# Rebalancing the kernel tail between the Scalar and Vector engines: output of the second-to-last expert and the final layernorm tiles

A Trainium2 kernel in raw Bass, reviewed for correctness before it was run.

## The reference

~~~python
import numpy as np
import jax
import jax.numpy as jnp
def _softmax(x, axis=-1):
    return jax.nn.softmax(x, axis=axis)
def _gelu(x):
    return jax.nn.gelu(x, approximate=True)
def _silu(x):
    return jax.nn.silu(x)
def _sigmoid(x):
    return jax.nn.sigmoid(x)
def _layernorm(x, axis=-1, eps=1e-05):
    m = jnp.mean(x, axis=axis, keepdims=True)
    v = jnp.var(x, axis=axis, keepdims=True)
    return (x - m) / jnp.sqrt(v + eps)
def _scatter_add(tgt, idx, src, axis=0):
    return tgt.at[idx].add(src)
def _segment_sum(src, seg, n):
    return jax.ops.segment_sum(src, seg, n)
kernel_name = 'mk_decoder_postln_d1_seqx_r4_52bafe'
def setup_inputs(seed: int=0):
    np.random.seed(seed)
    _w = jnp.asarray
    def _rec_inputs():
        import jax
        import jax.numpy as jnp
        _rk = jax.random.key(seed)
        x = -0.0002928 + 1 * jax.random.normal(jax.random.fold_in(_rk, 1), (2, 1024, 256), jnp.float32)
        _lenS = 1024 - jax.random.randint(jax.random.fold_in(_rk, 7), (2,), 0, max(1, 1024 // 4) + 1, jnp.int32)
        _lenS2 = 64 - jax.random.randint(jax.random.fold_in(_rk, 8), (2,), 0, max(1, 64 // 4) + 1, jnp.int32)
        _ctx_1024P = jax.random.normal(jax.random.fold_in(_rk, 11), (2, 16, 256), jnp.float32)
        _ctx_1024c = jax.random.dirichlet(jax.random.fold_in(_rk, 511), 0.3 * jnp.ones((16,), jnp.float32), (2, 64))
        _ctx_1024t = jnp.einsum('bsk,bkd->bsd', _ctx_1024c, _ctx_1024P)
        _ctx_1024t = _ctx_1024t * jax.lax.rsqrt(jnp.mean(jnp.square(_ctx_1024t)) + 1e-12) * 0.953939
        ctx_1024 = 4.13588e-05 + 0.999923 * (_ctx_1024t + 0.3 * jax.random.normal(jax.random.fold_in(_rk, 611), (2, 64, 256), jnp.float32))
        return (x, ctx_1024)
    x, ctx_1024 = _rec_inputs()
    def _L0_attn_setup():
        import jax, jax.numpy as jnp
        import numpy as np
        B, T, D_MODEL, D_STATE = (8, 512, 256, 64)
        key = jax.random.key(seed)
        ks = jax.random.split(key, 10)
        def lecun(k, shape):
            fan_in = shape[0]
            return jax.random.normal(k, shape, dtype=jnp.float32) / jnp.sqrt(jnp.float32(fan_in))
        return {'x': jax.random.normal(ks[0], (B, T, D_MODEL), dtype=jnp.float32), 'W_in': lecun(ks[1], (D_MODEL, D_STATE)), 'b_in': jnp.zeros((D_STATE,), dtype=jnp.float32), 'W_gate': lecun(ks[2], (D_MODEL, D_MODEL)), 'b_gate': jnp.zeros((D_MODEL,), dtype=jnp.float32), 'W_out': lecun(ks[3], (D_MODEL, D_MODEL)), 'b_out': jnp.zeros((D_MODEL,), dtype=jnp.float32), 'A': lecun(ks[4], (D_STATE, D_STATE)) * 0.1, 'Bm': lecun(ks[5], (D_STATE, D_STATE)), 'C': lecun(ks[6], (D_MODEL, D_STATE)), 'D': lecun(ks[7], (D_MODEL, D_STATE))}
    _L0_attn_all = _L0_attn_setup()
    _L0_attn_in = {k: v for k, v in _L0_attn_all.items() if k in ('W_in', 'b_in', 'W_gate', 'b_gate', 'W_out', 'b_out', 'A', 'Bm', 'C', 'D')}
    del _L0_attn_all
    def _L0_xattn_setup():
        import jax, jax.numpy as jnp
        import numpy as np
        import math
        EMBED_DIM = 256
        NUM_HEADS = 16
        D_K = EMBED_DIM // NUM_HEADS
        B, S_DEC, S_ENC = (4, 256, 512)
        key = jax.random.key(seed)
        ks = jax.random.split(key, 12)
        s = 1.0 / math.sqrt(EMBED_DIM)
        return {'Q_decoder': jax.random.normal(ks[0], (B, S_DEC, EMBED_DIM), jnp.float32), 'K_encoder': jax.random.normal(ks[1], (B, S_ENC, EMBED_DIM), jnp.float32), 'V_encoder': jax.random.normal(ks[2], (B, S_ENC, EMBED_DIM), jnp.float32), 'Wq': jax.random.normal(ks[3], (EMBED_DIM, EMBED_DIM), jnp.float32) * s, 'bq': jnp.zeros((EMBED_DIM,), jnp.float32), 'Wk': jax.random.normal(ks[4], (EMBED_DIM, EMBED_DIM), jnp.float32) * s, 'bk': jnp.zeros((EMBED_DIM,), jnp.float32), 'Wv': jax.random.normal(ks[5], (EMBED_DIM, EMBED_DIM), jnp.float32) * s, 'bv': jnp.zeros((EMBED_DIM,), jnp.float32), 'Wo': jax.random.normal(ks[6], (EMBED_DIM, EMBED_DIM), jnp.float32) * s, 'bo': jnp.zeros((EMBED_DIM,), jnp.float32)}
    _L0_xattn_all = _L0_xattn_setup()
    _L0_xattn_in = {k: v for k, v in _L0_xattn_all.items() if k in ('Wq', 'bq', 'Wk', 'bk', 'Wv', 'bv', 'Wo', 'bo')}
    del _L0_xattn_all
    def _L0_ffn_setup():
        import jax, jax.numpy as jnp
        import numpy as np
        B, S, H = (4, 512, 256)
        E = 8
        GS = 2
        NG = E // GS
        F = int(H * 4 * (2.0 / 3.0))
        key = jax.random.key(seed)
        ks = jax.random.split(key, 7)
        sc_h = 1.0 / np.sqrt(H)
        sc_f = 1.0 / np.sqrt(F)
        return {'x': jax.random.normal(ks[0], (B, S, H), dtype=jnp.float32), 'Wr': jax.random.normal(ks[1], (H, E), dtype=jnp.float32) * sc_h, 'br': jnp.zeros((E,), dtype=jnp.float32), 'W_up': jax.random.normal(ks[2], (NG, H, F), dtype=jnp.float32) * sc_h, 'b_up': jax.random.normal(ks[3], (NG, F), dtype=jnp.float32) * 0.01, 'W_down': jax.random.normal(ks[4], (E, F, H), dtype=jnp.float32) * sc_f, 'b_down': jax.random.normal(ks[5], (E, H), dtype=jnp.float32) * 0.01}
    _L0_ffn_all = _L0_ffn_setup()
    _L0_ffn_in = {k: v for k, v in _L0_ffn_all.items() if k in ('Wr', 'br', 'W_up', 'b_up', 'W_down', 'b_down')}
    del _L0_ffn_all
    return {'x': x, 'ctx_1024': ctx_1024, 'L0_attn_W_in': _L0_attn_in['W_in'], 'L0_attn_b_in': _L0_attn_in['b_in'], 'L0_attn_W_gate': _L0_attn_in['W_gate'], 'L0_attn_b_gate': _L0_attn_in['b_gate'], 'L0_attn_W_out': _L0_attn_in['W_out'], 'L0_attn_b_out': _L0_attn_in['b_out'], 'L0_attn_A': _L0_attn_in['A'], 'L0_attn_Bm': _L0_attn_in['Bm'], 'L0_attn_C': _L0_attn_in['C'], 'L0_attn_D': _L0_attn_in['D'], 'L0_xattn_Wq': _L0_xattn_in['Wq'], 'L0_xattn_bq': _L0_xattn_in['bq'], 'L0_xattn_Wk': _L0_xattn_in['Wk'], 'L0_xattn_bk': _L0_xattn_in['bk'], 'L0_xattn_Wv': _L0_xattn_in['Wv'], 'L0_xattn_bv': _L0_xattn_in['bv'], 'L0_xattn_Wo': _L0_xattn_in['Wo'], 'L0_xattn_bo': _L0_xattn_in['bo'], 'L0_ffn_Wr': _L0_ffn_in['Wr'], 'L0_ffn_br': _L0_ffn_in['br'], 'L0_ffn_W_up': _L0_ffn_in['W_up'], 'L0_ffn_b_up': _L0_ffn_in['b_up'], 'L0_ffn_W_down': _L0_ffn_in['W_down'], 'L0_ffn_b_down': _L0_ffn_in['b_down']}
def reference(x, ctx_1024, L0_attn_W_in, L0_attn_b_in, L0_attn_W_gate, L0_attn_b_gate, L0_attn_W_out, L0_attn_b_out, L0_attn_A, L0_attn_Bm, L0_attn_C, L0_attn_D, L0_xattn_Wq, L0_xattn_bq, L0_xattn_Wk, L0_xattn_bk, L0_xattn_Wv, L0_xattn_bv, L0_xattn_Wo, L0_xattn_bo, L0_ffn_Wr, L0_ffn_br, L0_ffn_W_up, L0_ffn_b_up, L0_ffn_W_down, L0_ffn_b_down):
    import jax
    import jax.numpy as jnp
    def _L0_attn_ref(x, W_in, b_in, W_gate, b_gate, W_out, b_out, A, Bm, C, D):
        import jax, jax.numpy as jnp
        import numpy as np
        B, T, D_MODEL, D_STATE = (8, 512, 256, 64)
        u = x @ W_in + b_in
        gate = jax.nn.sigmoid(x @ W_gate + b_gate)
        u_t_first = jnp.swapaxes(u, 0, 1)
        h0 = jnp.zeros((x.shape[0], A.shape[0]), dtype=x.dtype)
        def step(h, u_t):
            h = h @ A + u_t @ Bm
            return (h, h)
        _, hs = jax.lax.scan(step, h0, u_t_first)
        hs = jnp.swapaxes(hs, 0, 1)
        y = jnp.einsum('btn,dn->btd', hs, C) + jnp.einsum('btn,dn->btd', u, D)
        y = y * gate
        return y @ W_out + b_out
    def _L0_xattn_ref(Q_decoder, K_encoder, V_encoder, Wq, bq, Wk, bk, Wv, bv, Wo, bo):
        import jax, jax.numpy as jnp
        import numpy as np
        import math
        EMBED_DIM = 256
        NUM_HEADS = 16
        D_K = EMBED_DIM // NUM_HEADS
        B, S_DEC, S_ENC = (4, 256, 512)
        b, sd, d = Q_decoder.shape
        se = K_encoder.shape[1]
        Q = (Q_decoder @ Wq + bq).reshape(b, sd, NUM_HEADS, D_K).transpose(0, 2, 1, 3)
        K = (K_encoder @ Wk + bk).reshape(b, se, NUM_HEADS, D_K).transpose(0, 2, 1, 3)
        V = (V_encoder @ Wv + bv).reshape(b, se, NUM_HEADS, D_K).transpose(0, 2, 1, 3)
        scores = jnp.einsum('bhqd,bhkd->bhqk', Q, K) / math.sqrt(D_K)
        attn = jax.nn.softmax(scores, axis=-1)
        out = jnp.einsum('bhqk,bhkd->bhqd', attn, V)
        out = out.transpose(0, 2, 1, 3).reshape(b, sd, d)
        return out @ Wo + bo
    def _L0_ffn_ref(x, Wr, br, W_up, b_up, W_down, b_down):
        import jax, jax.numpy as jnp
        import numpy as np
        B, S, H = (4, 512, 256)
        E = 8
        GS = 2
        NG = E // GS
        F = int(H * 4 * (2.0 / 3.0))
        b, s, h = x.shape
        n_tok = b * s
        k = n_tok // E
        xf = x.reshape(n_tok, h)
        logits = xf @ Wr + br
        Sm = jax.nn.softmax(logits, axis=-1)
        G_t, idx_t = jax.lax.top_k(Sm.T, k)
        G = G_t.T
        idx = idx_t.T
        tokens = xf[idx]
        group = jnp.arange(E) // GS
        Wu = W_up[group]
        bu = b_up[group]
        mid = jax.nn.silu(jnp.einsum('keh,ehf->kef', tokens, Wu) + bu)
        out = jnp.einsum('kef,efh->keh', mid, W_down) + b_down
        y = jnp.zeros_like(xf).at[idx].add(G[..., None] * out)
        return y.reshape(b, s, h)
    x = _layernorm(x + _L0_attn_ref(x, L0_attn_W_in, L0_attn_b_in, L0_attn_W_gate, L0_attn_b_gate, L0_attn_W_out, L0_attn_b_out, L0_attn_A, L0_attn_Bm, L0_attn_C, L0_attn_D), axis=-1)
    x = _layernorm(x + _L0_xattn_ref(x, ctx_1024, ctx_1024, L0_xattn_Wq, L0_xattn_bq, L0_xattn_Wk, L0_xattn_bk, L0_xattn_Wv, L0_xattn_bv, L0_xattn_Wo, L0_xattn_bo), axis=-1)
    x = _layernorm(x + _L0_ffn_ref(x, L0_ffn_Wr, L0_ffn_br, L0_ffn_W_up, L0_ffn_b_up, L0_ffn_W_down, L0_ffn_b_down), axis=-1)
    return x
_drawn_inputs = setup_inputs
def setup_inputs(seed=0):
    import zlib
    import numpy as np
    out = dict(_drawn_inputs(seed))
    spreads = {'L0_attn_b_in': (0.0, 0.1),
     'L0_attn_b_gate': (0.0, 0.378),
     'L0_attn_b_out': (0.0, 0.1),
     'L0_xattn_bq': (0.0, 0.1),
     'L0_xattn_bk': (0.0, 2.0),
     'L0_xattn_bv': (0.0, 0.1),
     'L0_xattn_bo': (0.0, 0.1),
     'L0_ffn_br': (0.0, 0.1)}
    factors = {'L0_ffn_b_up': 25.417, 'L0_ffn_b_down': 8.0}
    for name, (base, spread) in spreads.items():
        noise = np.random.default_rng([zlib.crc32(name.encode()), seed]).standard_normal(out[name].shape)
        drawn = base * np.exp(spread * noise) if base else spread * noise
        out[name] = jnp.asarray(drawn.astype(out[name].dtype))
    for name, factor in factors.items():
        out[name] = (out[name] * factor).astype(out[name].dtype)
    return out
~~~

## The kernel before

This version passed the check below.

Parts that the change does not touch are left out, as marked.

~~~python
from contextlib import ExitStack
import concourse.bass as bass
from concourse import mybir
def decoder_block(
    nc, x, ctx, w_in, b_in, w_gate, b_gate, w_out, b_out, a_mat, b_mat, c_mat, d_mat,
    wq, bq, wk, bk, wv, bv, wo, bo, wr, br, w_up, b_up, w_down, b_down, out,
):
    F32, F32R, BF16 = mybir.dt.float32, mybir.dt.float32r, mybir.dt.bfloat16
    F16 = mybir.dt.float16
    I32, U32 = mybir.dt.int32, mybir.dt.uint32
    I16 = mybir.dt.int16
    ALU, ACT, AX = mybir.AluOpType, mybir.ActivationFunctionType, mybir.AxisListType
    B, T, D = x.shape
    P = 128
    KC = D // P
    TOK = B * T
    L = 8
    CH = T // L
    NT = TOK // P
    NB = 4
    BLK = TOK // NB
    TPB = BLK // P
    NS = w_in.shape[1]
    SE = ctx.shape[1]
    DK = 16
    HD = D // DK
    PR = HD // 2
    E = wr.shape[1]
    TOP = TOK // E
    NG = w_up.shape[0]
    GS = E // NG
    F = w_up.shape[2]
    FC = -(-F // P)
    FP = FC * P
    FR = F - (FC - 1) * P
    assert 3 * FR + 2 == P
    RW = D + E
    EPS = 1e-5
    SCALE = DK ** -0.5
    ROUNDS = 15
    HIGH_ROUNDS = 7
    STEP = [2.0 ** (28 - 2 * r) for r in range(ROUNDS)]
    UNIT = [2.0 ** 16 if r < HIGH_ROUNDS else 1.0 for r in range(ROUNDS)]
    KQ = 3 * 32
    FAR = 4096
    PAIR = 2
    PAIRS = E // PAIR
    PR_ROWS = 16 * PAIR
    LAG = {"z1": -5, "mx": 2, "nmt": 6, "sc": 7}
    LOW_BY_DVE = 2
    EARLY_ROWS = 3
    LAST_THIRD = (8, 10, 12)
    SECOND_LATER = 2
    SECOND_LAST = 6
    CENTRE_UNIT = -4
    TURN_UNIT = 5
    THROUGH_UNIT = 6
    LOGITS_LATER, TURN_LATER = 2, 3
    BIASED_AT = {18: 0, 23: 1}
    HALF = TPB // 2 * P
    HALVES = 2 * NB
    SUMS_AT = {TPB * n + 11: n for n in range(NB)}
# ... lines 63 to 68 left out
    RAW_UNIT = NT + LAG["sc"]
    UNITS = range(LAG["z1"], max(Z2_AT) + 1)
    LEVELS = [1 << k for k in range(7)]
    SOFTMAX_AT = (slice(0, NT - TPB), slice(NT - TPB, NT))
    es = ExitStack()
    with es:
        def dram(name, shape):
            return nc.dram_tensor(name, shape, F32, kind="Internal").ap()
# ... lines 77 to 142 left out
        LGT = place("LGT", [P, P], F32)
# ... lines 144 to 151 left out
        X = place("X", [P, NT, RW], F32)
# ... lines 153 to 155 left out
        XH = place("XH", [P, NB, KC, BLK], F32R)
        XL = place("XL", [P, NB, KC, BLK], F32R)
        QH = place("QH", [P, 2, KC, BLK], F32R, offset_of["XH"])
        QL = place("QL", [P, 2, KC, BLK], F32R, offset_of["XL"])
        HU = place("HU", [P, TOK], F32)
        NMT = place("NMT", [P, 2, BLK], F32R, offset_of["HU"])
# ... lines 162 to 164 left out
        G = place("G", [P, NB, KC, BLK], F32)
        QS = place("QS", [P, 2, PR, BLK], F32R)
        PT0 = place("PT0", [P, PR, BLK], F32)
        PT = [PT0, PT1]
        WIN = [place(n, [P, KC, P], F32R) for n in ("WINH", "WINL")]
        WG = [place(n, [P, KC, D], F32R) for n in ("WGH", "WGL")]
        WOUT = place("WOUT", [P, KC, D], F32)
        WQ = place("WQ", [P, KC, D], F32)
        WO = place("WO", [P, KC, RW], F32)
        W1 = place("W1", [P, D], F32)
        KS = place("KS", [P, PR, B, P], F32R)
        KM = place("KM", [P, B, KC, HD // KC, SE], F32R)
        VB = place("VB", [P, B, PR, 2, DK], F32)
        SUMW = place("SUMW", [P, PR * 34], F32)
        ATT = place("ATT", [P, 4, KC, HALF], F32)
        PW = place("PW", [NS, L + 1, NS], F32, offset_of["ATT"])
        PB = place("PB", [NS, 6, NS], F32, end_of["PW"])
        TW = place("TW", [NS, 9, NS], F32)
        HS = place("HS", [NS, B, CH + 1], F32)
        NMF = place("NMF", [P, TPB, HD], F32)
        NMS = place("NMS", [P, 2, TPB, PR, 2, 2], F32R)
        REC = place("REC", [P, 2, P], F32, offset_of["W1"])
        assert end_of["REC"] <= end_of["W1"]
        SEL = place("SEL", [32, PR, P], F32R)
        SPREAD = place("SPREAD", [P, TPB, KC, P], F32, offset_of["SEL"])
        assert end_of["SPREAD"] <= end_of["SEL"]
        VAL = place("VAL", [P, 2, KC, HALF], F32, end_of["NMT"])
# ... lines 192 to 224 left out
        WUR = place("WUR", [P, 2, KC, FP], F32)
        WDR = place("WDR", [P, 2, FC, D], F32)
        XG = place("XG", [P, NT, RW], F32)
        assert end_of["WDR"] <= offset_of["X1_2"]
        FTH = place("FTH", [P, 4, KC, TOP], F32R, offset_of["X"])
        FTL = place("FTL", [P, 4, KC, TOP], F32R, end_of["FTH"])
        ML = place("ML", [P, 4, FC, TOP], F32R)
        MH = place("MH", [P, 4, FC, TOP], F32R)
        OHH = place("OHH", [P, PAIRS, NT, 16, PAIR], F16, offset_of["MH"] + 2 * FC * TOP * 4)
        OHL = place("OHL", [P, PAIRS, NT, 16, PAIR], F16, end_of["OHH"])
        OHT = place("OHT", [P, PAIRS, NT, 16, PAIR], F16, end_of["OHL"])
        token_b = place("token_b", [P, NT, PR_ROWS], F16, offset_of["MH"] + FC * TOP * 4)
        assert end_of["OHT"] <= end_of["MH"]
        WUH = place("WUH", [P, 2, KC, FP], F32R)
        WUL = place("WUL", [P, 2, KC, FP], F32R)
        WDH = place("WDH", [P, 3, FC, D], F32R)
        WDL = place("WDL", [P, 3, FC, D], F32R)
        OUT = place("OUT", [P, 4, D], F32)
        Y = place("Y", [P, NT, D], F32)
        ROWS = [place("ROWS0", [P, TOK], F32R, offset_of["WUR"]), place("ROWS1", [P, TOK], F32R)]
        row_id = place("row_id", [P, TOK], I32, offset_of["Y"])
        own_row = place("own_row", [P, 2], F32)
        OUTH = place("OUTH", [P, 2, D], F32R, end_of["ROWS0"])
        OUTL = place("OUTL", [P, 2, D], F32R, end_of["OUTH"])
        BY_PE = 4
        assert end_of["OUTL"] <= end_of["WUR"]
        LAST_GROUPS = ((0, 4), (4, 4), (8, 4), (12, 2), (14, 2))
        LAST_BY_ACT = 3
        top[0] = offset_of["ML"]
        bits = place("bits", [P, 2, P], I32)
        HV = place("HV", [P, P], F32)
        LV = place("LV", [P, P], F32)
# ... lines 257 to 277 left out
        bank = [es.enter_context(nc.psum_tensor(f"bank{k}", [P, 512], F32)) for k in range(8)]
# ... lines 279 to 282 left out
        def sem(name):
            return es.enter_context(nc.semaphore(name))
# ... lines 285 to 303 left out
        POWERS = [1 << k for k in range(9)]
# ... lines 305 to 318 left out
        CARRY_GATES = {0: [(0, 0)], 1: [(0, 1)], 4: [(1, 0)], 5: [(1, 1)], 6: [(2, 0)]}
        TABLES_AT = {11: (0, 1), 12: (3,), 18: (2,), 23: (8, 9)}
        TABLES_FIRST = {19: (4, 5), 20: (6, 7)}
        GATE_UNITS = {-1: (4, 5), 2: (6,), 3: (7,)}
        GATE_BANKS = (2, 3, 5, 4, 2, 3, 4, 5)
        Y_BANKS = ((2, 3), (2, 3), (4, 5), (4, 5))
        Q_BANK = 1
        POWER_AT = {j: POWERS[4 + j] for j in range(L // 2)}
        POWER_LAST = 0
# ... lines 328 to 331 left out
        KT_AT = {0: 0, 1: 1}
        V_LEVEL = 2
# ... lines 334 to 346 left out
        Y_UNIT = {2: 1, 3: 5}
# ... lines 348 to 405 left out
        FPAIRS = FC // 2
# ... lines 407 to 418 left out
        UP_BANKS = (0, 1, 2, 7)
# ... lines 420 to 438 left out
        def wait_moved(eng, name):
            k, u = turn_of[name]
            eng.wait_ge(moved[k], u + 1)
        def wait_up_low(eng, g):
            eng.wait_ge(*((wu_lo_pool, 1) if g == 0 else (wu_lo_dve, g)))
# ... lines 444 to 454 left out
        def sem_moved(name):
            return moved[turn_of[name][0]]
        def added(t):
            q, i = divmod(t, 2)
            return Y[:, t, :] if q < BY_PE else bank_of(("sum", q))[:, i * D:(i + 1) * D]
# ... lines 460 to 475 left out
        KS_IN = 16 * 3 * (PR // KC)
# ... lines 477 to 508 left out
        def chain(eng, s):
            count = [0]
            def link(ins):
                count[0] += 1
                ins.then_inc(s, 1)
                eng.wait_ge(s, count[0])
            return link
        block = es.enter_context(nc.Block())
# ... lines 517 to 519 left out
        def _(sp):
# ... lines 521 to 616 left out
            sp.wait_ge(routed_made, 1)
            for b in range(B):
                sp.dma_start(by_tiles(routed)[:, b], X[:, NT // B * b:NT // B * (b + 1), :]).then_inc(routed_out, 16)
            load_down(2)
            for g in range(2, NG):
                load_up(g)
                load_down(2 * g - 1)
                load_down(2 * g)
            load_down(E - 1)
            for e in range(E - 1):
                sp.wait_ge(scattered[e], 32)
            ys = summed.rearrange("(p i) d -> p i d", p=P)
            for q in (0, 1, 2, 4, 3, 5, 6, 7):
                sp.dma_start(Y[:, 2 * q:2 * q + 2, :], ys[:, 2 * q:2 * q + 2, :]).then_inc(y_in[q], 16)
            os_ = out.rearrange("b t d -> (b t) d").rearrange("(p i) d -> p i d", p=P)
            by_act = LAST_GROUPS[LAST_BY_ACT][0]
            for q in range(NT // 2):
                if 2 * q + 2 == by_act:
                    continue
                if 2 * q < by_act:
                    sp.wait_ge(ln3_out, 2 * q + 2)
                else:
                    sp.wait_ge(ln3_out_dve, 2 * q + 2 - by_act)
                sp.dma_start(os_[:, 2 * q:2 * q + 2, :], Y[:, 2 * q:2 * q + 2, :]).then_inc(y_out, 16)
            sp.wait_ge(y_out, 8 * NT)
            sp.wait_ge(summed_out, 16 * B)
            sp.wait_ge(routed_out, 16 * B)
        @block.gpsimd
        def _(pool):
            link = chain(pool, pool_step)
            pool.memset(win_s[:, :, 0:NS], 0.0).then_inc(win_zero, 1)
            pool.wait_ge(win_zero, 1)
            pool.memset(ones_b[:], 1.0).then_inc(ones_made, 1)
            link(pool.memset(ident[:], 0.0))
            pool.affine_select(out=ident[:], in_=ident[:], compare_op=ALU.not_equal, fill=1.0,
                               base=0, pattern=[[-1, P]], channel_multiplier=1).then_inc(ident_made, 1)
            pool.wait_ge(ident_made, 1)
            link(pool.memset(mx_s[NS:P, 0:NS], 0.0))
            pool.tensor_copy(mx_s[NS:P, NS:P], ident[NS:P, NS:P]).then_inc(mx_made, 1)
            pool.wait_ge(mx_made, 1)
            link(pool.memset(HU[0:NS, :].rearrange("p (b i c) -> p b i c", b=B, i=L)[:, :, 0, :], 0.0))
            pool.memset(HS[:, :, 0:1], 0.0).then_inc(starts_zero, 1)
            pool.wait_ge(starts_zero, 1)
            link(pool.memset(neg_half[:], -0.5))
# ... lines 661 to 715 left out
            for c in range(KC):
                wait_moved(pool, ("kt", c))
                for b in range(B):
                    pool.tensor_tensor(
                        KM[:, b, c], kt_s[:, c, b * SE:(b + 1) * SE].unsqueeze(1).to_broadcast([P, HD // KC, SE]),
                        mask_hi3[:].unsqueeze(2).to_broadcast([P, HD // KC, SE]), ALU.mult).then_inc(km_made, 1)
            scaled = [0]
            pool.wait_ge(km_made, 4)
            pool.wait_ge(kh_made, 1)
            pool.tensor_tensor(kl_s[:], kf_s[:], kh_s[:].bitcast(F32), ALU.subtract).then_inc(kl_made, 1)
            pool.wait_ge(kl_made, 1)
            pool.wait_ge(sel_in, 16 * B)
            link(pool.memset(SPREAD[:], 0.0))
            for i in range(TPB):
# ... lines 730 to 732 left out
                last.then_inc(spread_made, 1)
            def scale(k, width=1, shifted=True):
                at = slice(k, k + width)
                pool.wait_ge(ln_var, k + width)
                link(pool.tensor_scalar(var_eps[:, at].unsqueeze(2), mean_var[:, at, 1:2], EPS, None, ALU.add))
                pool.tensor_tensor(rstd[:, at], var_eps[:, at], neg_half[:, 0:width], ALU.pow).then_inc(ln_pool, 1)
                scaled[0] += 1
                pool.wait_ge(ln_pool, scaled[0])
                if shifted:
                    pool.tensor_scalar(shift[:, k:k + 1], mean_var[:, k, 0:1], rstd[:, k:k + 1], -1.0,
                                       ALU.mult, ALU.mult).then_inc(ln_scale, 1)
            def second_normalise(t):
                k = norm_at[2, t]
                pool.tensor_scalar(X[:, t, 0:D], X[:, t, 0:D], mean_var[:, k, 0:1], rstd[:, k:k + 1],
                                   ALU.subtract, ALU.mult).then_inc(ln2_out, 1)
            for g in UNITS:
                n = block_of(g, "x1t")
# ... lines 750 to 773 left out
            def down_low(e):
                pool.wait_ge(wd_hi, e + 1)
                if e >= 3:
                    wait_filled(pool, ("dn", e - 3, 1))
                last = WDR[:, e % 2, FC - 1]
                pool.tensor_scalar(last, last, stack_low[:, 1:2], None, ALU.mult).then_inc(wd_masked, 1)
                pool.tensor_tensor(WDL[:, e % 3, 0:FC - 1], WDR[:, e % 2, 0:FC - 1],
                                   WDH[:, e % 3, 0:FC - 1].bitcast(F32), ALU.subtract)
# ... lines 782 to 798 left out
            for e in range(E - 1):
                if e:
                    pool.wait_ge(scattered[e - 1], 32)
                for h in range(2):
                    wait_moved(pool, ("dn", e, h))
                    pool.indirect_dma_start(
                        summed, bass.IndirectOffsetOnAxis(ap=idx[:, 2 * e + h:2 * e + h + 1].bitcast(U32), axis=0),
                        OUT[:, (2 * e + h) % 4, :], None, compute_op=ALU.add).then_inc(scattered[e], 16)
        @block.scalar
        def _(act):
# ... lines 809 to 816 left out
            def whole(w, src, arrived):
                act.wait_ge(arrived, 16)
                act.activation(w[0][:], src[:], ACT.Copy).then_inc(w_hi, 1)
            whole(WIN, win_s, win_in)
            def x_high(n):
                for c in range(KC):
                    wait_filled(act, ("xt", n, c))
                    act.activation(XH[:, n, c], bank_of(("xt", n, c))[:], ACT.Copy).then_inc(xh_made, 1)
            x_high(0)
            for n in range(NB):
# ... lines 827 to 834 left out
                wait_filled(act, ("tw", m))
                act.activation(TW[:, n + 1, :], bank[5][0:NS, 0:NS], ACT.Copy).then_inc(moved[5], 1)
                if n == 1:
                    whole(WG, wg_s, wg_in)
# ... lines 839 to 861 left out
            for k in range(len(LEVELS)):
# ... lines 863 to 865 left out
                if k == 2:
                    wait_filled(act, "w1")
                    act.activation(W1[:], bank[3][:, 0:D], ACT.Copy).then_inc(moved[3], 1)
                if k in KT_AT:
                    c = KT_AT[k]
                    wait_filled(act, ("kt", c))
                    act.activation(kt_s[:, c], bank[c][:, 0:B * SE], ACT.Identity, bias=bk_c[:, c:c + 1])\
                        .then_inc(moved[c], 1)
                if k == 2:
                    wait_moved(act, ("kt", 0))
# ... lines 876 to 880 left out
                if k == 3:
                    act.wait_ge(kf_made, 2)
                    act.activation(kh_s[:], kf_s[:], ACT.Copy).then_inc(kh_made, 1)
            wait_moved(act, ("carry", len(LEVELS) - 1))
            act.activation(HU[0:NS, :].rearrange("p (b i c) -> p b i c", b=B, i=L)[:, :, 0, :], HS[:, :, 0:CH],
                           ACT.Copy).then_inc(h_start, 1)
            gate_out(2)
            gate_out(3)
            def normalise(which, t):
                k = norm_at[which, t]
                act.wait_ge(*((ln_scale, t + 1) if which == 1 else (ln3_shift, t // 4 + 1)))
                r = Y[:, t, :] if which == 3 else X[:, t, 0:D]
                act.activation(r, added(t) if which == 3 else r, ACT.Identity, bias=shift[:, k:k + 1], scale=rstd[:, k:k + 1])\
                    .then_inc(ln1_out if which == 1 else ln3_out, 1)
            def exps(m, j):
                if j == 0 and m == 0:
# ... lines 897 to 910 left out
            def down_high(e, part=None):
                if part in (None, 0):
                    act.wait_ge(wd_in[e % 2], 80 * (e // 2 + 1))
                    if e >= 3:
                        wait_filled(act, ("dn", e - 3, 1))
                for p, (f, n) in enumerate(((0, 2), (2, 2), (4, 1)) if part is not None else ((0, FC - 1),)):
                    if part in (None, p):
                        act.activation(WDH[:, e % 3, f:f + n], WDR[:, e % 2, f:f + n], ACT.Copy)
                if part in (None, 3):
                    act.activation(WDH[:, e % 3, FC - 1], WDR[:, e % 2, FC - 1], ACT.Identity,
                                   bias=stack_one[:, 1:2], scale=stack_sign[:, 1:2]).then_inc(wd_hi, 1)
            def up_high(g, part=None, half=None):
                if part in (None, 0) and half in (None, 0):
# ... lines 924 to 928 left out
                if part is None:
                    act.activation(WUH[:, g % 2], WUR[:, g % 2], ACT.Copy).then_inc(wu_hi, 1)
                else:
                    at = slice(0, FP) if half is None else slice(half * FP // 2, (half + 1) * FP // 2)
# ... lines 933 to 938 left out
            for g in UNITS:
                n = block_of(g, "x1t")
                if n is not None:
                    for c in range(KC):
                        wait_filled(act, ("x1t", n, c))
                        if n >= 2:
                            wait_filled(act, ("gate", 2 * n))
                            wait_filled(act, ("gate", 2 * n + 1))
                        act.activation(X1[n][:, c], bank[c][:], ACT.Copy).then_inc(moved[c], 1)
                if live(g - 1, "z1"):
                    normalise(1, g - 1 - LAG["z1"])
# ... lines 950 to 954 left out
                for half in range(2):
# ... lines 956 to 958 left out
                    if half == 0 and block_of(g, "nmt") is not None:
# ... lines 960 to 967 left out
                        elif n >= 2:
                            wait_filled(act, ("sc", n - 2, 1))
                        act.activation(QS[KQ:P, n % 2, 0, :], bank[0][0:32, :], ACT.Copy).then_inc(qm_made, 1)
                        act.activation(NMT[0:32, n % 2, :], bank[0][0:32, :], ACT.Copy).then_inc(moved[0], 1)
                        wait_moved(act, ("nmt", n))
                        act.activation(QS[KQ:P, n % 2, 1, :], NMT[0:32, n % 2, :].bitcast(F32), ACT.Copy)\
# ... lines 974 to 987 left out
                if n is not None:
                    wait_filled(act, ("lg", n))
                    if n == 0:
                        act.activation(bo_through[:], bank_of(("lg", n))[:, P:P + E], ACT.Copy).then_inc(bo_out, 1)
                    else:
                        wait_filled(act, ("lgt", n - 1))
                    act.activation(LGT[:], bank_of(("lg", n))[:, 0:P], ACT.Copy).then_inc(sem_moved(("lg", n)), 1)
                if g == TURN_UNIT:
                    wait_filled(act, "wot")
                    act.activation(wot_s[:].rearrange("p c n -> p (c n)"), bank_of("wot")[:], ACT.Copy).then_inc(sem_moved("wot"), 1)
                if g == THROUGH_UNIT:
                    wait_filled(act, "wrw")
                    act.activation(WO[:, :, D:RW], bank_of("wrw")[:, 0:KC * E].rearrange("p (c e) -> p c e", c=KC),
                                   ACT.Copy).then_inc(sem_moved("wrw"), 1)
            up_high(0, 0, 0)
            up_high(0, 0, 1)
# ... lines 1004 to 1007 left out
            act.wait_ge(s2_made, 1)
            act.activation(X[:, :, D:RW], S2[:], ACT.Copy).then_inc(routed_made, 1)
            up_high(0, 1, 1)
            def tokens_spread():
# ... lines 1012 to 1033 left out
            def middle_high(e, p):
# ... lines 1035 to 1043 left out
                if e >= 4 and p == 0:
                    wait_filled(act, ("dn", e - 4, 1))
                act.wait_ge(mid_made, FPAIRS * e + p + 1)
                if p < FPAIRS - 1:
                    act.activation(MH[:, e % 4, 2 * p:2 * p + 2], mid, ACT.Copy).then_inc(mh_made, 1)
                else:
                    act.activation(MH[:, e % 4, FC - 2], mid[:, 0], ACT.Copy)
                    act.activation(MH[:, e % 4, FC - 1], mid[:, 1], ACT.Identity, bias=stack_one[:, 0:1],
                                   scale=stack_sign[:, 0:1]).then_inc(mh_made, 1)
            for step in expert_steps:
                e = step[1]
                if step[0] == "gt":
                    if e == 0:
                        wait_filled(act, "first_rows")
                        act.activation(FTH[:, 0, :, 0:P], bank_of("first_rows")[:, 0:TOP].rearrange("p (c n) -> p c n", c=KC),
                                       ACT.Copy).then_inc(fth_made, 1)
                    wait_filled(act, step)
                    if e >= 4:
                        wait_filled(act, ("up", e - 4, FPAIRS - 1))
                    got = bank_of(step)[:, :].rearrange("p (c n) -> p c n", c=KC)
                    at = slice(P if e == 0 else 0, TOP)
                    act.activation(FTH[:, e % 4, :, at], got[:, :, at], ACT.Copy).then_inc(fth_made, 1)
                if step[0] == "up":
                    middle_high(*step[1:])
                    if step[2] == 0 and 3 <= e + 1 < E:
                        down_high(e + 1)
                    if step[2] == 1 and e % GS == 0 and 2 <= e // GS + 1 < NG:
                        up_high(e // GS + 1)
            for h in range(2):
                wait_filled(act, ("dn", E - 1, h))
                act.activation(OUTH[:, h], bank[3 + h][:, 0:D], ACT.Copy, scale=XG[:, NT - 2 + h, D + E - 1:D + E])\
                    .then_inc(outh_made, 1)
            act.activation(warm[:], half_mask[:, 0:1], ACT.Sqrt)
            def root(group):
                t0, count = LAST_GROUPS[group]
                at = slice(2 * NT + t0, 2 * NT + t0 + count)
                act.wait_ge(ln_var, 2 * NT + t0 + count)
                act.activation(var_eps[:, at].unsqueeze(2), mean_var[:, at, 1:2], ACT.Sqrt, bias=eps_c[:, 0:1])\
                    .then_inc(ln3_root, 1)
            def normalise_group(group):
                t0, count = LAST_GROUPS[group]
                for t in range(t0, t0 + count):
                    normalise(3, t)
            root(0)
            normalise_group(0)
            root(1)
            normalise_group(1)
            root(2)
            for t in range(*LAST_THIRD[:2]):
                normalise(3, t)
            root(3)
            root(4)
            for t in range(*LAST_THIRD[1:]):
                normalise(3, t)
            q = LAST_GROUPS[LAST_BY_ACT][0] // 2 - 1
            act.wait_ge(ln3_out, 2 * q + 2)
            act.dma_start(out.rearrange("b t d -> (b t) d").rearrange("(p i) d -> p i d", p=P)[:, 2 * q:2 * q + 2, :],
                          Y[:, 2 * q:2 * q + 2, :]).then_inc(y_out, 16)
        @block.tensor
        def _(pe):
            order = [0] * 8
            def turn(name):
                k, u = turn_of[name]
                assert order[k] == u, name
                order[k] += 1
                if u:
                    pe.wait_ge(moved[k], u)
                return bank[k]
            def split_matmuls(o, pairs):
                last, n = None, 0
                for (ah, al), (bh, bl) in pairs:
                    for a, b in ((ah, bh), (ah, bl), (al, bh)):
                        last = pe.matmul(o, a, b, start=(n == 0), stop=(n == 3 * len(pairs) - 1))
                        n += 1
                return last
            def both(w, *at):
                return tuple(x[at] for x in w)
            def keep_busy(b, n):
                for _ in range(n):
                    pe.matmul(bank[b][:, :], ones_b[:], ones_b[:].unsqueeze(1).to_broadcast([P, 4, P]),
                              start=True, stop=True)
            ALLP = slice(None)
            def power(m):
# ... lines 1127 to 1135 left out
                if m == 1:
                    pe.matmul(o[:, 0:NS], mx_s[0:NS, :], rhs, start=True, stop=True).then_inc(filled[4], 1)
                else:
                    pe.matmul(o[0:NS, 0:width * NS], TW[:, l, :], rhs, start=True, stop=True).then_inc(filled[4], 1)
                if m < 256:
                    o = turn(("tw", m))
                    pe.matmul(o[0:NS, 0:NS], own, TW[:, l, :], start=True, stop=True).then_inc(filled[5], 1)
            def x_transposed(n):
                pe.wait_ge(x_in[n], 16)
# ... lines 1145 to 1180 left out
            def output_weight():
                o = turn("w1")
                wait_moved(pe, "cd")
                pe.wait_ge(mx_made, 1)
                pe.matmul(o[:, 0:D], mx_s[:], cdt_s[:], start=True, stop=True).then_inc(filled[3], 1)
            hu4 = HU[:].rearrange("p (b i c) -> p b i c", b=B, i=L)
            for n in range(NB):
# ... lines 1188 to 1606 left out
        def _(dve):
# ... lines 1608 to 1801 left out
            LATE = NT - TPB
# ... lines 1803 to 1902 left out
            for r in range(ROUNDS):
# ... lines 1904 to 1910 left out
                if r == 0:
                    dve.tensor_scalar(bits[:, 1], found, 0xFFFF, None, ALU.bitwise_and).then_inc(moved[0], 1)
                if r == 1:
                    wait_moved(dve, "st")
# ... lines 1915 to 1925 left out
                dve.scalar_tensor_tensor(junk_n[:], bank_of(name)[:, 0:3], TOP - 0.5, steps[:, r, 0:3], ALU.is_ge,
                                         ALU.mult, accum_out=back[:, r:r + 1]).then_inc(sem_moved(name), 1)
            wait_moved(dve, ("tot", ROUNDS - 1))
            link(dve.tensor_scalar(low_end[:], back[:, ROUNDS - 1:ROUNDS], low_part[:, 0:1], -1.0, ALU.add, ALU.mult))
# ... lines 1930 to 1936 left out
            dve.tensor_tensor(gt[:], probs, limit, ALU.is_gt)
            dve.tensor_tensor(ge[:], probs, limit, ALU.is_ge).then_inc(moved[3], 1)
            wait_moved(dve, "thr")
            dve.tensor_tensor(eq[:], ge[:], gt[:], ALU.subtract).then_inc(equal_in, 1)
            dve.tensor_tensor_scan(flat(cig), flat(reset_g), flat(gt), 0.0, ALU.mult, ALU.add).then_inc(above_in, 1)
            dve.wait_ge(equal_in, 1)
            dve.tensor_tensor_scan(flat(cie), flat(reset_e), flat(eq), 0.0, ALU.mult, ALU.add).then_inc(equal_in, 1)
            wait_filled(dve, "pg")
            dve.tensor_scalar(flat(slot_g), bank[4][:, 0:P], FAR - 1.0, None, ALU.add).then_inc(moved[4], 1)
            wait_filled(dve, "pe")
            wait_moved(dve, "pg")
            dve.scalar_tensor_tensor(slot[:].rearrange("p t e -> p e t"), bank[5][:, 0:P].rearrange("p (e t) -> p e t", e=E),
                                     FAR - 1.0, slot_g[:], ALU.add, ALU.min).then_inc(moved[5], 1)
            wait_moved(dve, "pe")
            dve.tensor_scalar(digits[:, 1], slot[:], 15, None, ALU.bitwise_and).then_inc(digits_made, 1)
# ... lines 1952 to 1963 left out
            def numbered(k):
# ... lines 1965 to 1967 left out
                dve.tensor_tensor(OHT[:, k].rearrange("p t s e -> p (t s e)"), OHL[:, k].rearrange("p t s e -> p (t s e)"),
                                  token_b[:].rearrange("p t s -> p (t s)"), ALU.mult).then_inc(onehot_made, 1)
            def by_slot(k):
                rows = slice(0, PR_ROWS)
# ... lines 1972 to 1993 left out
            def experts_out(e):
                for h in range(2):
                    s = 2 * e + h
                    wait_filled(dve, ("dn", e, h))
                    if e >= 2:
                        dve.wait_ge(scattered[e - 2], 32)
                    dve.tensor_scalar(OUT[:, s % 4, :], bank[3 + h][:, 0:D], XG[:, s, D + e:D + e + 1], None,
                                      ALU.mult).then_inc(moved[3 + h], 1)
            def middle_low(e, p):
                o = bank_of(("up", e, p))
# ... lines 2004 to 2021 left out
            for step in expert_steps:
                e = step[1]
                if step[0] == "gt":
                    got = bank_of(step)[:, :].rearrange("p (c n) -> p c n", c=KC)
                    if e == 0:
                        dve.wait_ge(fth_made, 1)
                        dve.tensor_tensor(FTL[:, 0, :, 0:P], bank_of("first_rows")[:, 0:TOP].rearrange("p (c n) -> p c n", c=KC),
                                          FTH[:, 0, :, 0:P].bitcast(F32), ALU.subtract).then_inc(sem_moved("first_rows"), 1)
                    dve.wait_ge(fth_made, e + 2)
                    at = slice(P if e == 0 else 0, TOP)
                    dve.tensor_tensor(FTL[:, e % 4, :, at], got[:, :, at], FTH[:, e % 4, :, at].bitcast(F32),
                                      ALU.subtract).then_inc(sem_moved(step), 1)
                if step == ("up", 0, 0):
                    one_hots(PAIRS - 1)
                    numbered(PAIRS - 1)
                if step[0] == "up":
                    if step == ("up", 0, 1):
                        by_slot(PAIRS - 1)
                        by_row(PAIRS - 1)
                    middle_low(*step[1:])
                    if step[2] == 1 and LOW_BY_DVE <= e + 1 < E:
                        down_low(e + 1)
                    if step[2] == 2 and e % GS == 0 and e // GS + 1 < NG:
                        g = e // GS + 1
                        dve.wait_ge(wu_hi, g + 1)
                        dve.tensor_tensor(WUL[:, g % 2], WUR[:, g % 2], WUH[:, g % 2].bitcast(F32),
                                          ALU.subtract).then_inc(wu_lo_dve, 1)
                    if step[2] == 2 and e in (E - 3, E - 2):
                        h = e - (E - 3)
                        dve.wait_ge(rows_ready, 2)
                        wait_up_low(dve, NG - 1)
                        dve.tensor_scalar(ROWS[h][:], row_id[:], own_row[:, h:h + 1], None, ALU.is_equal)\
                            .then_inc(rows_made, 1)
                if step[0] == "dn" and e < E - 1:
                    experts_out(e)
            for h in range(2):
                dve.wait_ge(outh_made, h + 1)
                dve.scalar_tensor_tensor(OUTL[:, h], bank[3 + h][:, 0:D], XG[:, NT - 2 + h, D + E - 1:D + E],
                                         OUTH[:, h].bitcast(F32), ALU.mult, ALU.subtract).then_inc(moved[3 + h], 1)
            def last_sum(q):
                if q < BY_PE:
                    dve.wait_ge(y_in[q], 16)
                    wait_filled(dve, ("sum", q))
                    r = Y[:, 2 * q:2 * q + 2, :].rearrange("p t d -> p (t d)")
                    dve.tensor_tensor(r, bank_of(("sum", q))[:], r, ALU.add).then_inc(sem_moved(("sum", q)), 1)
            def last_statistics(q):
                last_sum(q)
                if q:
                    mean_variance(3, 2 * q - 1)
                if q < BY_PE:
                    wait_moved(dve, ("sum", q))
                else:
                    wait_filled(dve, ("sum", q))
                for t in (2 * q, 2 * q + 1):
                    dve.bn_stats(bn6[:, 2 * NT + t, :], added(t)).then_inc(ln_stats, 1)
                mean_variance(3, 2 * q)
            def last_scale(group, shifted):
                t0, count = LAST_GROUPS[group]
                at = slice(2 * NT + t0, 2 * NT + t0 + count)
                dve.wait_ge(ln3_root, group + 1)
                link(dve.reciprocal(rstd[:, at], var_eps[:, at]))
                if shifted:
                    dve.scalar_tensor_tensor(shift[:, at].unsqueeze(2), mean_var[:, at, 0:1], -1.0,
                                             rstd[:, at].unsqueeze(2), ALU.mult, ALU.mult).then_inc(ln3_shift, 1)
            def last_normalise(group):
                t0, count = LAST_GROUPS[group]
                for t in range(t0, t0 + count):
                    k = 2 * NT + t
                    dve.tensor_scalar(Y[:, t, :], added(t), mean_var[:, k, 0:1], rstd[:, k:k + 1],
                                      ALU.subtract, ALU.mult).then_inc(ln3_out_dve, 1)
            for q in range(3):
                last_statistics(q)
            last_scale(0, True)
            last_statistics(3)
            last_statistics(4)
            last_scale(1, True)
            last_statistics(5)
            last_statistics(6)
            last_scale(2, True)
            last_statistics(7)
            mean_variance(3, NT - 1)
            last_scale(3, False)
            last_normalise(3)
            last_scale(4, False)
            last_normalise(4)
_INPUTS = ["x", "ctx_1024", "L0_attn_W_in", "L0_attn_b_in", "L0_attn_W_gate", "L0_attn_b_gate", "L0_attn_W_out",
           "L0_attn_b_out", "L0_attn_A", "L0_attn_Bm", "L0_attn_C", "L0_attn_D", "L0_xattn_Wq", "L0_xattn_bq",
           "L0_xattn_Wk", "L0_xattn_bk", "L0_xattn_Wv", "L0_xattn_bv", "L0_xattn_Wo", "L0_xattn_bo", "L0_ffn_Wr",
           "L0_ffn_br", "L0_ffn_W_up", "L0_ffn_b_up", "L0_ffn_W_down", "L0_ffn_b_down"]
def kernel(**inputs):
    import numpy as np
    from concourse import bacc
    from concourse.bass_utils import run_bass_kernel_spmd
    nc = bacc.Bacc("TRN2", target_bir_lowering=False, num_devices=1)
    arrays, args = {}, []
    for name in _INPUTS:
        a = np.ascontiguousarray(inputs[name])
        arrays[f"in_{name}"] = a
        args.append(nc.dram_tensor(f"in_{name}", a.shape, mybir.dt.from_np(a.dtype), kind="ExternalInput").ap())
    out = nc.dram_tensor("out", arrays["in_x"].shape, mybir.dt.float32, kind="ExternalOutput").ap()
    decoder_block(nc, *args, out)
    return run_bass_kernel_spmd(nc, [arrays], core_ids=[0]).results[0]["out"]
~~~

## The change

The change takes work off the Vector engine at the end of the kernel. The gated output of expert E-2 is scaled out of PSUM by the Scalar engine, so the Vector engine can go straight on with the last expert's low parts. In the final layernorm the Vector engine keeps tiles 12 to 14, and the Scalar engine normalises tile 15 once the last group's scale and shift are ready. The last store therefore waits on both engines.

~~~diff
--- before.py
+++ after.py
@@ -634,10 +634,13 @@
                 if 2 * q + 2 == by_act:
                     continue
                 if 2 * q < by_act:
                     sp.wait_ge(ln3_out, 2 * q + 2)
+                elif q < NT // 2 - 1:
+                    sp.wait_ge(ln3_out_dve, 2 * q + 2 - by_act)
                 else:
-                    sp.wait_ge(ln3_out_dve, 2 * q + 2 - by_act)
+                    sp.wait_ge(ln3_out_dve, NT - 1 - by_act)
+                    sp.wait_ge(ln3_out, by_act + 1)
                 sp.dma_start(os_[:, 2 * q:2 * q + 2, :], Y[:, 2 * q:2 * q + 2, :]).then_inc(y_out, 16)
             sp.wait_ge(y_out, 8 * NT)
             sp.wait_ge(summed_out, 16 * B)
             sp.wait_ge(routed_out, 16 * B)
@@ -1068,8 +1071,15 @@
                     if step[2] == 0 and 3 <= e + 1 < E:
                         down_high(e + 1)
                     if step[2] == 1 and e % GS == 0 and 2 <= e // GS + 1 < NG:
                         up_high(e // GS + 1)
+                if step == ("dn", E - 2):
+                    for h in range(2):
+                        s = 2 * e + h
+                        wait_filled(act, ("dn", e, h))
+                        act.wait_ge(scattered[e - 2], 32)
+                        act.activation(OUT[:, s % 4, :], bank[3 + h][:, 0:D], ACT.Copy, scale=XG[:, s, D + e:D + e + 1])\
+                            .then_inc(moved[3 + h], 1)
             for h in range(2):
                 wait_filled(act, ("dn", E - 1, h))
                 act.activation(OUTH[:, h], bank[3 + h][:, 0:D], ACT.Copy, scale=XG[:, NT - 2 + h, D + E - 1:D + E])\
                     .then_inc(outh_made, 1)
@@ -1098,8 +1108,9 @@
             q = LAST_GROUPS[LAST_BY_ACT][0] // 2 - 1
             act.wait_ge(ln3_out, 2 * q + 2)
             act.dma_start(out.rearrange("b t d -> (b t) d").rearrange("(p i) d -> p i d", p=P)[:, 2 * q:2 * q + 2, :],
                           Y[:, 2 * q:2 * q + 2, :]).then_inc(y_out, 16)
+            normalise(3, NT - 1)
         @block.tensor
         def _(pe):
             order = [0] * 8
             def turn(name):
@@ -2051,9 +2062,9 @@
                         dve.wait_ge(rows_ready, 2)
                         wait_up_low(dve, NG - 1)
                         dve.tensor_scalar(ROWS[h][:], row_id[:], own_row[:, h:h + 1], None, ALU.is_equal)\
                             .then_inc(rows_made, 1)
-                if step[0] == "dn" and e < E - 1:
+                if step[0] == "dn" and e < E - 2:
                     experts_out(e)
             for h in range(2):
                 dve.wait_ge(outh_made, h + 1)
                 dve.scalar_tensor_tensor(OUTL[:, h], bank[3 + h][:, 0:D], XG[:, NT - 2 + h, D + E - 1:D + E],
@@ -2082,14 +2093,12 @@
                 link(dve.reciprocal(rstd[:, at], var_eps[:, at]))
                 if shifted:
                     dve.scalar_tensor_tensor(shift[:, at].unsqueeze(2), mean_var[:, at, 0:1], -1.0,
                                              rstd[:, at].unsqueeze(2), ALU.mult, ALU.mult).then_inc(ln3_shift, 1)
-            def last_normalise(group):
-                t0, count = LAST_GROUPS[group]
-                for t in range(t0, t0 + count):
-                    k = 2 * NT + t
-                    dve.tensor_scalar(Y[:, t, :], added(t), mean_var[:, k, 0:1], rstd[:, k:k + 1],
-                                      ALU.subtract, ALU.mult).then_inc(ln3_out_dve, 1)
+            def last_normalise(t):
+                k = 2 * NT + t
+                dve.tensor_scalar(Y[:, t, :], added(t), mean_var[:, k, 0:1], rstd[:, k:k + 1],
+                                  ALU.subtract, ALU.mult).then_inc(ln3_out_dve, 1)
             for q in range(3):
                 last_statistics(q)
             last_scale(0, True)
             last_statistics(3)
@@ -2100,11 +2109,12 @@
             last_scale(2, True)
             last_statistics(7)
             mean_variance(3, NT - 1)
             last_scale(3, False)
-            last_normalise(3)
-            last_scale(4, False)
-            last_normalise(4)
+            last_normalise(LAST_GROUPS[3][0])
+            last_scale(4, True)
+            for t in range(LAST_GROUPS[3][0] + 1, NT - 1):
+                last_normalise(t)
 _INPUTS = ["x", "ctx_1024", "L0_attn_W_in", "L0_attn_b_in", "L0_attn_W_gate", "L0_attn_b_gate", "L0_attn_W_out",
            "L0_attn_b_out", "L0_attn_A", "L0_attn_Bm", "L0_attn_C", "L0_attn_D", "L0_xattn_Wq", "L0_xattn_bq",
            "L0_xattn_Wk", "L0_xattn_bk", "L0_xattn_Wv", "L0_xattn_bv", "L0_xattn_Wo", "L0_xattn_bo", "L0_ffn_Wr",
            "L0_ffn_br", "L0_ffn_W_up", "L0_ffn_b_up", "L0_ffn_W_down", "L0_ffn_b_down"]
~~~

## The check

The check is the build for the chip, then a run in the instruction-level simulator with its race detector on. The run must end, and the outputs must be finite and agree with the reference within bounds. The ways it can end:

A. it passes
B. a data race: two accesses to the same memory (SBUF, PSUM or DRAM) that nothing orders, a PSUM bank conflict among them
C. a semaphore race: a wait that different increments can meet, or an increment or clear that is not ordered with a wait and can change what the wait sees
D. deadlock or hang: instructions wait on each other for ever, whether the build finds the cycle, the simulator stops, or the run times out
E. NaN or inf turns up in an output or on the way
F. wrong values: finite, but they differ from the reference by more than the check allows
G. a read of memory that was never written or still holds another tile's data, or an access out of bounds
H. the build refuses the kernel: no space, an operand or instruction that the hardware rules do not allow, or a check of the builder such as low-precision accumulation
I. the chip stops the program with an error

## The review, before the run

Numbers used: NT=16, E=8, TPB=4, `by_act`=12, BY_PE=4.

**Expert 6 output on ACT.**
- `experts_out(e)` covers both halves in one DVE step, so steps have the form `("dn", e)` and `step == ("dn", E - 2)` should match once.
- Tiles s=12,13 use OUT slots 0 and 1, last used by expert 4. ACT waits `scattered[e - 2]` at 32, which is two scatters of 16.
- `moved[3+h]` still gets one increment per turn. PE cannot fill dn 6 before DVE has moved dn 5, and DVE touches dn 7 only after `outh_made`. The mixed incrementers are therefore ordered.
- XG was read by PE for gt 6, and ACT waited on that fill. The Copy with a per-partition scale is the form OUTH already uses.
- No cycle appears if the omitted schedule has ACT and PE walk `expert_steps` in one order. The dn 6 fill needs only earlier ACT and DVE work.

**A lost DVE order: `row_id` under Y.** `row_id` shares Y's first 8 KiB. DVE reads it for ROWS[1] at `("up", 6, 2)`, and SP overwrites it after `scattered[6]`. Previously `experts_out(6)` on DVE ordered the two. Now the order must come through ACT. If dn 6 follows any up step of expert 7, `act.wait_ge(mid_made, FPAIRS * e + p + 1)` puts ACT behind DVE work issued after ROWS[1]. The three WDH buffers suggest such a lag. The step list is not shown, so a small risk remains.

**Final counts.**
- `ln3_shift` now gets four increments (groups 0, 1, 2, 4). `normalise(3, 15)` waits for 15//4+1 = 4, which is group 4.
- `root(4)` is issued before that wait, so there is no deadlock.
- `ln3_out` reaches 13 and SP waits for 13. `ln3_out_dve` reaches 3. SP's q=6 waits for 2 (tiles 12 and 13), and q=7 waits for 3.
- `y_out` gets seven DMAs from SP and one from ACT, 128 in all, against `8 * NT` = 128.
- `rstd` finishes through `link` before `shift` is made, so ACT sees both. Values and shapes match the old formula.

**PSUM bank of sum 7: least trusted.** `added(t)` maps tiles 14 and 15 to q=7. Since q is not below BY_PE, both operands lie in `bank_of(("sum", 7))`, columns 0:256 and 256:512, on all 128 partitions.

DVE issues `last_scale(4, True)`, then tiles 13 and 14. ACT is released for tile 15 by that same `last_scale`. Nothing orders ACT's read against DVE's `last_normalise(14)`. ACT does not wait on `ln3_out_dve`, and DVE does not wait on the thirteenth `ln3_out`.

The overlap is real. DVE's tile 13 takes about (120+256)/0.96 ≈ 390 ns, then tile 14 opens the bank. ACT's read starts shortly after the shift and lasts roughly 585 ns with its two pointer operands.

The columns are disjoint and both accesses are reads, so no value is at stake in a byte-wise model. The Trainium skill's PSUM page nevertheless counts this as a collision. Two different engines on one bank and 32-partition quadrant collide, ScalarE read against VectorE read included, even at disjoint columns.

In the old code DVE normalised both tiles of each of the last two banks. ACT's tiles 8 to 11 came only after DVE's statistics on those banks. The old split thus fell on bank boundaries, and this one cuts through a bank. A detector that works by bank will report it. One that ignores read against read will let it pass.

A sound version would have ACT wait for `ln3_out_dve` at 3, or keep tiles 14 and 15 on one engine.

**Numerics and build.** The work is the same fp32 affine on another engine, with operand forms already used. Nothing new is uninitialised.

Chances: A 37, B 54, C 2, D 3, E 0.5, F 1, G 1, H 1, I 0.5.

Forecast: B

## The result

The version failed with a data race.

~~~text
RaceCondition: Single-core race (core 0)
WRITE(Y_187) without proper synchronization with prior op READ(row_id_190) which is DVE instruction #457, but this WRITE is only synchronized with DVE instructions through #456. The current op is SDMA packets on HWDGE queue of SP (qSPDynamicHW) engines 0,1,2,3,4,5,6,7,8,9,10,11,12,13,14,15 (#151 on engine 0).
Prior Instruction I-4566 : DVE TensorScalarPtr wait:S[wu_lo_dve]>=3 out=[dt.float32r@ROWS1_189_set:[[2048, 128], [1, 2048]]] in=[dt.int32@row_id_190_set:[[2048, 128], [1, 2048]], dt.float32@own_row_191_set+1:[[2, 128], [1, 1]]] op0=AluOpType.is_equal reverse0=False op1=AluOpType.bypass reverse1=False apply_transpose=False is_tensor_scalar_addr=False is_scalar_tensor_tensor=False is_tensor_tensor_scan=False negate_second_output=False  update:S[rows_made]++1
Current Instruction I-426 :  SP DMACopy wait:S[scattered6]>=32 out=[dt.float32@Y_187_set:[[4096, 128], [1, 512]]] in=[dt.float32@summed_rows_set:[[4096, 128], [1, 512]]] queue=qSPDynamicHW mode=Copy oob_is_err=True cce_op=AluOpType.bypass single_packet=False ant_dge_precooked=True  update:S[y_in0]+=16
~~~

## The repair

A later version passed the same check. Against the failing version:

~~~diff
--- before.py
+++ after.py
@@ -617,35 +617,35 @@
             sp.wait_ge(routed_made, 1)
             for b in range(B):
                 sp.dma_start(by_tiles(routed)[:, b], X[:, NT // B * b:NT // B * (b + 1), :]).then_inc(routed_out, 16)
             load_down(2)
             for g in range(2, NG):
                 load_up(g)
                 load_down(2 * g - 1)
                 load_down(2 * g)
             load_down(E - 1)
+            sp.wait_ge(rows_made, 2)
             for e in range(E - 1):
                 sp.wait_ge(scattered[e], 32)
             ys = summed.rearrange("(p i) d -> p i d", p=P)
             for q in (0, 1, 2, 4, 3, 5, 6, 7):
                 sp.dma_start(Y[:, 2 * q:2 * q + 2, :], ys[:, 2 * q:2 * q + 2, :]).then_inc(y_in[q], 16)
             os_ = out.rearrange("b t d -> (b t) d").rearrange("(p i) d -> p i d", p=P)
             by_act = LAST_GROUPS[LAST_BY_ACT][0]
             for q in range(NT // 2):
                 if 2 * q + 2 == by_act:
                     continue
                 if 2 * q < by_act:
                     sp.wait_ge(ln3_out, 2 * q + 2)
                 elif q < NT // 2 - 1:
                     sp.wait_ge(ln3_out_dve, 2 * q + 2 - by_act)
                 else:
-                    sp.wait_ge(ln3_out_dve, NT - 1 - by_act)
-                    sp.wait_ge(ln3_out, by_act + 1)
+                    sp.wait_ge(ln3_out, by_act + 2)
                 sp.dma_start(os_[:, 2 * q:2 * q + 2, :], Y[:, 2 * q:2 * q + 2, :]).then_inc(y_out, 16)
             sp.wait_ge(y_out, 8 * NT)
             sp.wait_ge(summed_out, 16 * B)
             sp.wait_ge(routed_out, 16 * B)
         @block.gpsimd
         def _(pool):
             link = chain(pool, pool_step)
             pool.memset(win_s[:, :, 0:NS], 0.0).then_inc(win_zero, 1)
             pool.wait_ge(win_zero, 1)
@@ -1103,19 +1103,20 @@
                 normalise(3, t)
             root(3)
             root(4)
             for t in range(*LAST_THIRD[1:]):
                 normalise(3, t)
             q = LAST_GROUPS[LAST_BY_ACT][0] // 2 - 1
             act.wait_ge(ln3_out, 2 * q + 2)
             act.dma_start(out.rearrange("b t d -> (b t) d").rearrange("(p i) d -> p i d", p=P)[:, 2 * q:2 * q + 2, :],
                           Y[:, 2 * q:2 * q + 2, :]).then_inc(y_out, 16)
-            normalise(3, NT - 1)
+            for t in (NT - 2, NT - 1):
+                normalise(3, t)
         @block.tensor
         def _(pe):
             order = [0] * 8
             def turn(name):
                 k, u = turn_of[name]
                 assert order[k] == u, name
                 order[k] += 1
                 if u:
                     pe.wait_ge(moved[k], u)
@@ -2106,20 +2107,19 @@
             last_scale(1, True)
             last_statistics(5)
             last_statistics(6)
             last_scale(2, True)
             last_statistics(7)
             mean_variance(3, NT - 1)
             last_scale(3, False)
             last_normalise(LAST_GROUPS[3][0])
             last_scale(4, True)
-            for t in range(LAST_GROUPS[3][0] + 1, NT - 1):
-                last_normalise(t)
+            last_normalise(LAST_GROUPS[3][0] + 1)
 _INPUTS = ["x", "ctx_1024", "L0_attn_W_in", "L0_attn_b_in", "L0_attn_W_gate", "L0_attn_b_gate", "L0_attn_W_out",
            "L0_attn_b_out", "L0_attn_A", "L0_attn_Bm", "L0_attn_C", "L0_attn_D", "L0_xattn_Wq", "L0_xattn_bq",
            "L0_xattn_Wk", "L0_xattn_bk", "L0_xattn_Wv", "L0_xattn_bv", "L0_xattn_Wo", "L0_xattn_bo", "L0_ffn_Wr",
            "L0_ffn_br", "L0_ffn_W_up", "L0_ffn_b_up", "L0_ffn_W_down", "L0_ffn_b_down"]
 def kernel(**inputs):
     import numpy as np
     from concourse import bacc
     from concourse.bass_utils import run_bass_kernel_spmd
     nc = bacc.Bacc("TRN2", target_bir_lowering=False, num_devices=1)
~~~

## Which parts matter

Each of these was run through the same check:

- only the part of the repair at lines 626 to 626 (from `for e in range(E - 1):`) of the failing version: failed with a data race ("PsumBankConflict: PSUM bank conflict (core 0): Activation READ(bank6) and the earlier DVE READ(bank6) both use PSUM bank 6, partitions 0-31, and nothing orders them: the earlier instruction is DVE instruction #511 and engine Activation is only synchronized with DVE instructions through #509. Two engines may not access one 2048-byte PSUM bank within the same 32-partition quadrant at the same time, reads included and whether or not their bytes overlap (here partitions 0-127 on DVE and 0-127 on Activation): the bank is one single-ported RAM per partition an")
- the repair without its part at lines 641 to 642 (from `sp.wait_ge(ln3_out_dve, NT - 1 - by_act)`) of the failing version: deadlocked ("DeadlockException: Deadlock detected! / simulate(): machine quiescent with 5 timeline(s) still parked — deadlock: /   core 0 I-448: parked on SemWait { wait: SyncWait { sync_type: semaphore, id: 163, ant_name: Some("ln3_out_dve"), wait_mode: sem_ge_imm, wait_value: Some(3), wait_reg: None }, receive_overhead_ns: 0 }")
- the repair without its part at lines 1112 to 1112 (from `normalise(3, NT - 1)`) of the failing version: deadlocked ("DeadlockException: Deadlock detected! / simulate(): machine quiescent with 5 timeline(s) still parked — deadlock: /   core 0 I-448: parked on SemWait { wait: SyncWait { sync_type: semaphore, id: 162, ant_name: Some("ln3_out"), wait_mode: sem_ge_imm, wait_value: Some(14), wait_reg: None }, receive_overhead_ns: 0 }")
- the repair without its part at lines 2115 to 2116 (from `for t in range(LAST_GROUPS[3][0] + 1, NT - 1):`) of the failing version: failed with a data race ("PsumBankConflict: PSUM bank conflict (core 0): Activation READ(bank6) and the earlier DVE READ(bank6) both use PSUM bank 6, partitions 0-31, and nothing orders them: the earlier instruction is DVE instruction #511 and engine Activation is only synchronized with DVE instructions through #509. Two engines may not access one 2048-byte PSUM bank within the same 32-partition quadrant at the same time, reads included and whether or not their bytes overlap (here partitions 0-127 on DVE and 0-127 on Activation): the bank is one single-ported RAM per partition an")
- only the part of the repair at lines 641 to 642 (from `sp.wait_ge(ln3_out_dve, NT - 1 - by_act)`) of the failing version: failed with a data race, as before
- only the part of the repair at lines 1112 to 1112 (from `normalise(3, NT - 1)`) of the failing version: failed with a data race, as before

## Why

There are two separate faults in the version. The first is the one the tool reported.

**First fault: `row_id` under `Y`.** `row_id` is placed at `offset_of["Y"]`. It holds 2048 int32 per partition, 8 KiB, which covers the first eight 1 KiB tiles of `Y`. DVE reads it twice, for `ROWS[0]` and `ROWS[1]`. The second read is in the step with `step[2] == 2` and `e == E - 2`, which is expert 6.

SP overwrites those bytes with the `Y` loads after `sp.wait_ge(scattered[e], 32)`. It has no wait of its own on the reads.

Before the change the order ran through DVE's program order. DVE built `ROWS[1]`, then ran `experts_out(6)`, which raised `moved[3 + h]`. Pool waited for that in `wait_moved(pool, ("dn", e, h))`, scattered, and `scattered[6]` released SP.

The change gives expert 6's output to ACT and limits DVE to `e < E - 2`. The same increments now come from ACT, so `scattered[6]` no longer shows that DVE passed `ROWS[1]`.

F is 682, so FC is 6 and FPAIRS is 3. Pair 2 is therefore the last pair, and DVE runs `middle_low(6, 2)` just before `ROWS[1]` in the same step. The matmuls of dn 6 presumably need that low part but not `ROWS[1]`. That fits the message: SP is synchronized through DVE #456, and the read is #457. The bodies involved are left out, so the identity of #456 is an inference.

**Second fault: one bank, two engines.** Tiles 14 and 15 are both read from the bank of sum 7. `last_scale(4, True)` releases ACT for tile 15, and DVE then does tiles 13 and 14. Nothing orders ACT's tile 15 against DVE's tile 14.

The run with only the SP wait added ends in `PsumBankConflict` on bank 6. The earlier access is DVE #511, and ACT is synchronized only through #509. By counting, #509 fits the shift made in `last_scale`, #510 tile 13 and #511 tile 14.

**The repair.**
- `sp.wait_ge(rows_made, 2)` cures the first fault. Each `ROWS` instruction raises `rows_made` by one, so 2 means both reads of `row_id` are done before any `Y` load. The run with this part alone gets past the reported race.
- The other three parts cure the second fault by giving ACT both tiles of the last bank. DVE keeps only tiles 12 and 13, so the split falls on a bank boundary.
- These three parts depend on each other. `ln3_out_dve` now ends at 2, so keeping SP's wait for 3 deadlocks. `ln3_out` must reach 14, so leaving ACT with one tile deadlocks. Leaving tile 14 on DVE brings the bank conflict back.
- None of the three bears on the first fault. The SP wait change alone and the ACT loop alone each failed with a data race as before. The DVE part alone was not run.

Both cures are real orderings or a removal of the sharing; neither merely quiets the check.

Reverting only the move of expert 6's output to ACT should also restore the first order (not run). Having ACT wait for `ln3_out_dve` at 3 before tile 15 should also remove the bank conflict (not run).

The evidence does not settle why the ACT waits on expert 7's middle parts, if any came earlier, failed to supply the order. `expert_steps` and the producer of `mid_made` are left out.

## On a chip

The `Y` load could replace row ids while DVE still compares them and so spoil `ROWS[1]`; the code shows the overlap and the tool message the missing order. The path through PE, ACT and two scatters may make the load late enough in practice, but no timing is shown. The bank conflict is also a chip matter: by the Trainium skill's PSUM page, a ScalarE read against a VectorE read on one bank and quadrant at the same time raises `PSUM_COLLISION`, and colliding reads mostly return wrong data.

## The review in hindsight

The letter was right, and the place named as least trusted is a real fault: the run with only the SP wait added reports exactly that bank conflict. It is not the fault that came first.

The review did find the first one, under "A lost DVE order", and then rated it "a small risk". That rating rested on "If dn 6 follows any up step of expert 7, `act.wait_ge(mid_made, FPAIRS * e + p + 1)` puts ACT behind DVE work issued after ROWS[1]". It left the step order as a condition, made likely only by "The three WDH buffers suggest such a lag", and it assumed that DVE raises `mid_made` after `ROWS[1]`. Neither can be read in the lines shown.

The shown code gave reason for less trust. The only wait shown directly before the `Y` loads is on `scattered`, and no wait on `rows_made` stands there. FPAIRS is 3, so `ROWS[1]` comes after the last `middle_low` of expert 6. The direct data path into dn 6 therefore need not include it. An order that rests on unseen lines should have kept more weight beside the bank conflict.

The review's counts for `ln3_out` and `ln3_out_dve` were not tested to the end: the version itself and the run with only the SP wait added both stopped at a race first. Nothing contradicts the counts for `ln3_shift` and `y_out`, which the repair keeps.

## What to carry to other kernels

When work moves to another engine, list what the old engine's program order was guarding, including buffers the moved work never touches. Any later reuse of aliased memory that relied on that order needs another order after every earlier access, such as the wait on `rows_made` here. When a PSUM evacuation is split between ScalarE and VectorE, put the split on a bank boundary or a 32-partition quadrant boundary, or add a wait, because two reads of disjoint columns in one bank and quadrant still conflict when they overlap in time. When tiles change engine, recount every final wait: a threshold left too high deadlocks, and one left too low can be met too early.
